# A change to a kernel

A Trainium2 kernel in raw Bass. Each change is traced through the code before it is run; then its result is given, and at the end why.

## The inputs

The reference program's inputs, by name, type and shape:

~~~text
x: float32 [32, 64, 512]
ctx_1024: float32 [32, 64, 128]
mask_SxS2_ff0: float32 [64, 64]
L0_attn_Wq_d: float32 [512, 12]
L0_attn_bq_d: float32 [12]
L0_attn_W_qk: float32 [12, 128]
L0_attn_b_qk: float32 [128]
L0_attn_Wkv_d: float32 [512, 4]
L0_attn_bkv_d: float32 [4]
L0_attn_Wv_u: float32 [4, 512]
L0_attn_bv_u: float32 [512]
L0_attn_Wo: float32 [512, 512]
L0_attn_bo: float32 [512]
L0_ffn_W_up: float32 [512, 512]
L0_ffn_gate_w: float32 [4, 512]
L0_ffn_expert_bias: float32 [4]
L0_ffn_lora_A: float32 [4, 8, 512]
L0_ffn_lora_B: float32 [4, 512, 8]
L1_attn_up_w: float32 [128, 512]
L1_attn_gate_w: float32 [128, 512]
L1_attn_local_point: float32 [128]
L1_attn_local_approx_output: float32 [512, 128]
L1_attn_fuse_weight: float32 [512, 128, 6]
L1_attn_discount_factor: float32 [6]
L1_attn_ffn_gate_w: float32 [1248, 512]
L1_attn_ffn_up_w: float32 [1248, 512]
L1_attn_ffn_down_w: float32 [512, 1248]
L1_xattn_Wq: float32 [64, 64]
L1_xattn_Wk: float32 [64, 64]
L1_xattn_Wv: float32 [64, 64]
L1_xattn_Wskip: float32 [64, 64]
L1_ffn_gate_w: float32 [512, 8]
L1_ffn_up_w: float32 [512, 1024]
L1_ffn_down_w: float32 [1024, 512]
L1_ffn_fc1_w: float32 [512, 256]
L1_ffn_fc2_w: float32 [256, 512]
L1_ffn_expert_w: float32 [256, 256]
L1_ffn_ln_gamma: float32 [512]
L1_ffn_ln_beta: float32 [512]
~~~

## The kernel

This version passes the check below. Parts that the changes do not touch are left out, as marked.

~~~python
import math
from contextlib import ExitStack
import concourse.bass as bass
from concourse import mybir
F32 = mybir.dt.float32
F16 = mybir.dt.float16
BF16 = mybir.dt.bfloat16
ALU = mybir.AluOpType
ACT = mybir.ActivationFunctionType
AX = mybir.AxisListType
NSEQ, S, D = 32, 64, 512
TOK = NSEQ * S
NT = TOK // 128
KB = D // 128
NC = 4
TC = NT // NC
# ... lines 17 to 64 left out
def wait_apart(eng, sem, value, marks):
    eng.wait_ge(sem, value)
    eng.sem_inc(marks, 1)
def norm_tile(nc, held, xn, t):
    return nc.vector.tensor_scalar(xn, held.X[:, t, :], held.mv[:, t, 0:1], held.rstd[:, t, 0:1],
# ... lines 70 to 78 left out
def rstd_chunk(nc, pool, held, c, stats, steps):
    pool.wait_ge(stats, (2 * TC + 1) * (c + 1))
    rstd_steps(nc, pool, held, slice(TC * c, TC * c + TC), steps)
def rstd_steps(nc, pool, held, tiles, steps):
    nc.gpsimd.tensor_scalar(held.ve[:, tiles], held.mv[:, tiles, 1], EPS, None, ALU.add).then_inc(held.rs_ready, 1)
# ... lines 84 to 110 left out
def update_tile(v, nc, held, c, i, ready, x_sum, scale, read, marks, credit=1):
    t = TC * c + i
    v.wait_ge(ready, t + 1)
    nc.vector.scalar_tensor_tensor(held.X[:, t, :], x_sum, 1.0 / scale, held.X[:, t, :],
                                   ALU.mult, ALU.add).then_inc(read, 1)
    stats_tile(v, nc, held, c, i, read, t + 1 + credit, marks)
def stats_tile(v, nc, held, c, i, read, read_at, marks):
    apart, stats = marks
    k = (2 * TC + 1) * c + 2 * i
    wait_apart(v, read, read_at, apart)
    nc.vector.bn_stats(held.st[:, i, :], held.X[:, TC * c + i, :]).then_inc(stats, 1)
    wait_apart(v, stats, k + 1, apart)
    nc.vector.bn_aggr(held.mvc[:, i, :], held.st[:, i, :]).then_inc(stats, 1)
    if i == TC - 1:
        v.wait_ge(stats, k + 2)
        nc.vector.tensor_scalar(held.mv[:, bass.ds(TC * c, TC), :], held.mvc[:], 1.0, None, ALU.mult).then_inc(stats, 1)
NU = 2 * TC
UH = H // 2
def soft_unit(nc, v, sems, bufs, u, slot, credit=0):
# ... lines 130 to 133 left out
    nc.vector.tensor_reduce(top[:, slot, :], scores, AX.X, ALU.max).then_inc(top_ready, 1)
# ... lines 135 to 142 left out
def transpose_unit(nc, pe, held, sems, p_t, prob, u, slot):
    exp_ready, pt_ready, t_ready = sems
    pe.wait_ge(exp_ready, u + 1)
    for b in range(2):
        pe.wait_ge(pt_ready, 2 * u + b + 1)
# ... lines 148 to 152 left out
def high_pt(nc, act, sems, pt, p_t, u, slot, credit=0):
    t_ready, v_ready, pt_high = sems
    for b in range(2):
        act.wait_ge(t_ready, 2 * u + b + 5)
        if b == 0:
            act.wait_ge(v_ready, u + 1 + credit)
        nc.scalar.activation(pt[0][:, slot, b, :], p_t[:, b, :], ACT.Copy, scale=PS).then_inc(pt_high, 1)
def low_pt(nc, v, pt_high, pt_ready, pt, p_t, u, slot):
    for b in range(2):
        v.wait_ge(pt_high, 2 * u + b + 1)
        nc.vector.scalar_tensor_tensor(pt[1][:, slot, b, :], p_t[:, b, :], PS, pt[0][:, slot, b, :],
                                       ALU.mult, ALU.subtract).then_inc(pt_ready, 1)
def stage_a(nc, held, a):
    with ExitStack() as es:
        def sb(name, shape, dt=F32):
            return es.enter_context(nc.sbuf_tensor("a_" + name, shape, dt))
        def sem(name):
            held.used_up.append(nc.alloc_semaphore("a_" + name))
            return held.used_up[-1]
        def pb(name, shape):
            return es.enter_context(nc.psum_tensor("a_" + name, shape, F32))
# ... lines 174 to 186 left out
        pt = [sb("pt_high", [128, 3, 2, D], F16), sb("pt_low", [128, 3, 2, D], F16)]
# ... lines 188 to 217 left out
        vb_clear, xn_ready, tr_ready, xt_ready, lat_ready, kf_ready, kh_ready, keys_ready, bd_ready, vt_ready, \
            vb_high, vb_ready, q_ready, q_high, q_low, s_ready, top_ready, m_ready, mx_ready, st_ready, exp_ready, \
            pt_high, pt_ready, v_ready, rec_ready, z_ready, zt_ready, zt_high, zt_low, o_ready, x_read, bn_ready, \
            stats, wc_high, wc_split, x_stats, bd_clear, bd_in, kq_clear, id_ready, pat, cast, wkq_ready, wqk_ready, wv_ready, \
            fold_ready, wvo_read, y_high, y_low, growth_ready, growth_exp, delta_ready, par_v, masks_ready, next_clear, kt_in, cd_in, next_high, next_ks, next_low, next_vb, par_a, par_b, par_c = (sem(n) for n in (
                "vb_clear", "xn_ready", "tr_ready", "xt_ready", "lat_ready", "kf_ready", "kh_ready", "keys_ready",
                "bd_ready", "vt_ready", "vb_high", "vb_ready", "q_ready", "q_high", "q_low", "s_ready", "top_ready",
                "m_ready", "mx_ready", "st_ready", "exp_ready", "pt_high", "pt_ready", "v_ready", "rec_ready",
                "z_ready", "zt_ready", "zt_high", "zt_low", "o_ready", "x_read", "bn_ready", "stats", "wc_high", "wc_split", "x_stats", "bd_clear", "bd_in",
# ... lines 227 to 229 left out
        wc_in = sem("wc_in")
        x_in = [sem(f"x_in_{q}") for q in range(NC)]
# ... lines 232 to 238 left out
        after = {N: [("P", NC - 1, 1), ("Y", NC - 1, 2)], N + 1: [("P", NC - 1, 2)]}
# ... lines 240 to 254 left out
        held.rs_steps = 4 * NC - 2
# ... lines 256 to 259 left out
        with nc.Block() as block:
            @block.sync
            def _(sp):
                def fetch(dst, src, signal):
                    sp.dma_start(dst, src).then_inc(signal, 16)
                def fetch_x(q):
                    fetch(held.X[:, TC * q:TC * q + TC, :],
# ... lines 267 to 308 left out
            def _(pool):
# ... lines 310 to 321 left out
                def rstd(c):
                    tiles = slice(TC * c, TC * c + TC)
                    pool.wait_ge(x_stats, 2 * TC * (c + 1))
                    nc.gpsimd.tensor_scalar(held.ve[:, tiles], held.mv[:, tiles, 1], EPS, None,
                                            ALU.add).then_inc(held.rs_ready, 1)
# ... lines 327 to 329 left out
                def low_p(n):
                    pool.wait_ge(pt_high, n + 1)
                    nc.gpsimd.tensor_tensor(pt[1][:, n % 3, :, :], ex[:, n % 2, :, :], pt[0][:, n % 3, :, :],
                                            ALU.subtract).then_inc(pt_ready, 1)
# ... lines 334 to 358 left out
                def rstd_next(c):
                    tiles = slice(TC * c, TC * c + TC)
                    pool.wait_ge(stats, TC * (c + 1))
                    nc.gpsimd.tensor_scalar(held.ve[:, tiles], held.mv[:, tiles, 1], EPS, None,
                                            ALU.add).then_inc(held.rs_ready, 1)
                    pool.wait_ge(held.rs_ready, 2 * NC + 2 * c + 1)
                    nc.gpsimd.tensor_tensor(held.rstd[:, tiles, 0], held.ve[:, tiles], held.mhalf[:, tiles],
                                            ALU.pow).then_inc(held.rs_ready, 1)
                halves = [(slice(64 * h, 64 * h + 64), h) for h in range(2)]
                bn, vn, cn = held.b_bd, held.b_vb, held.b_cd[:, 0, :, :]
                def next_step(m):
                    if m < 2:
                        nc.gpsimd.memset(vn[m], 0.0).then_inc(next_clear, 1)
                    elif m == 2:
                        pool.wait_ge(next_clear, 2)
                        pool.wait_ge(pt_ready, N - 12)
# ... lines 375 to 393 left out
                    elif m == 8:
                        pool.wait_ge(next_vb, 1)
                        pool.wait_ge(pt_ready, N - 2)
# ... lines 397 to 400 left out
                    else:
                        pool.wait_ge(pt_ready, N - 1)
# ... lines 403 to 409 left out
                for n in range(N):
# ... lines 411 to 417 left out
                    if n in (N - 6, N - 3):
                        rstd_next(0 if n == N - 6 else 1)
                rstd_next(2)
                pool.wait_ge(held.rs_ready, 4 * NC - 2)
            @block.vector
            def _(v):
                made = 0
                def step(ins):
                    nonlocal made
                    made += 1
                    ins.then_inc(cast, 1)
                def stats_x(c):
                    v.wait_ge(x_in[c], 16)
                    for i in range(TC):
                        nc.vector.bn_stats(xst[:, i, :], held.X[:, TC * c + i, :]).then_inc(x_stats, 1)
# ... lines 433 to 459 left out
                def values(c):
                    v.wait_ge(vt_ready, c + 1)
                    v.wait_ge(vb_clear, 4)
                    if c >= 2:
                        v.wait_ge(v_ready, 2 * TC * (c - 1))
# ... lines 465 to 468 left out
                    for h in range(2):
                        r = slice(64 * h, 64 * h + 64)
                        v.wait_ge(vb_high, 2 * c + h + 1)
                        nc.vector.tensor_tensor(vb[1][r, c % 2, :, h, 0:DL], vt[r], vb[0][r, c % 2, :, h, 0:DL],
                                                ALU.subtract).then_inc(vb_ready, 1)
# ... lines 474 to 478 left out
                def peak(n):
# ... lines 480 to 482 left out
                    nc.vector.tensor_reduce(top[:, n % 2, :], p_s[:].rearrange("p b (h k) -> p (b h) k", k=S),
                                            AX.X, ALU.max).then_inc(top_ready, 1)
                def norm_z(t):
                    c, i = t // TC, t % TC
                    sums = p_v[:, 0:2 * UH * (DL + 1)].rearrange("p (s h n) -> p s h n", s=2, n=DL + 1)
                    v.wait_ge(v_ready, 2 * t + 2)
                    nc.vector.reciprocal(rec[:], sums[:, :, :, DL]).then_inc(rec_ready, 1)
                    if c:
                        v.wait_ge(zt_ready, c)
                    v.wait_ge(rec_ready, t + 1)
                    nc.vector.tensor_tensor(z[:, i, :, :, :], sums[:, :, :, 0:DL],
                                            rec[:].rearrange("p s (h a) -> p s h a", a=1)
                                            .broadcast_to([128, 2, UH, DL]), ALU.mult).then_inc(z_ready, 1)
# ... lines 496 to 499 left out
                def update(c, i):
                    t = TC * c + i
                    v.wait_ge(o_ready, t + 1)
                    nc.vector.scalar_tensor_tensor(held.X[:, t, :], bank(("P" if c == NC - 1 else "O", c, i)), 1.0 / (AS * WS),
                                                   held.X[:, t, :], ALU.mult, ALU.add).then_inc(x_read, 1)
                def measure(c, i):
                    t = TC * c + i
                    v.wait_ge(x_read, t + 1)
                    nc.vector.bn_stats(held.st[:, i, :], held.X[:, t, :]).then_inc(bn_ready, 1)
                    v.wait_ge(bn_ready, t + 1)
                    nc.vector.bn_aggr(held.mv[:, t, :], held.st[:, i, :]).then_inc(stats, 1)
# ... lines 511 to 520 left out
                def latent_weights():
# ... lines 522 to 529 left out
                    nc.vector.tensor_scalar(held.kq_bias[:], kq_raw, held.ident[:, 96 + 2 * QL:97 + 2 * QL], AS,
                                            ALU.add, ALU.mult).then_inc(wkq_ready, 1)
                def query_weights():
                    qr = slice(96, 97 + 2 * QL)
                    step(nc.vector.tensor_scalar(wqk_s[qr, :, :], wqk_raw[qr, :, :], WS, None, ALU.mult))
                    v.wait_ge(cast, made)
# ... lines 536 to 541 left out
                    v.wait_ge(cast, made)
# ... lines 543 to 565 left out
                def split_bvo():
# ... lines 567 to 570 left out
                    v.wait_ge(cast, made)
                    nc.vector.scalar_tensor_tensor(held.bvo[:], bvo_h, held.ident[0:2, 1:2], bvo,
                                                   ALU.mult, ALU.subtract).then_inc(wvo_read, 1)
                def make_onehot():
                    v.wait_ge(par_c, 160)
                    v.wait_ge(pat, 17)
                    step(nc.vector.tensor_reduce(held.mask_b[:], sel_b, AX.X, ALU.add))
                    step(nc.vector.tensor_reduce(mask_top, mask4, AX.X, ALU.max))
                    for m in (0, 64):
                        step(nc.vector.tensor_tensor(held.onehot[:, m:m + 64], held.ident[:, 0:64], held.ident[:, 64:128],
                                                     ALU.add))
                    v.wait_ge(cast, made)
                    nc.vector.tensor_scalar(held.mask_bs[:], held.mask_b[:], AS, None, ALU.mult).then_inc(masks_ready, 1)
                    step(nc.vector.tensor_scalar(mask4, mask4, mask_top, DH ** 0.5 * XS * AS, ALU.subtract, ALU.mult))
                def make_masks():
                    v.wait_ge(cast, made)
                    step(nc.vector.tensor_copy(held.mk01[:], mask4))
                    v.wait_ge(cast, made)
                    step(nc.vector.tensor_tensor(mask_rest, mask4, held.mk01[:], ALU.subtract))
                    v.wait_ge(cast, made)
                    step(nc.vector.tensor_copy(held.mk01[64:128, :], mask_rest[64:128, :]))
                    step(nc.vector.tensor_copy(held.mk2[:], mask_rest))
                    v.wait_ge(cast, made)
# ... lines 594 to 620 left out
                def after_peak(c, j):
# ... lines 622 to 641 left out
                    if c == NC - 1:
                        for t in ((0, 1), (2, 3), (4, 5), (6,), (7,), (8,), (9,), (10, 11))[j]:
                            measure(t // TC, t % TC)
                        if j == 7:
                            update(c, 0)
                            measure(c, 0)
# ... lines 648 to 655 left out
                step(nc.vector.tensor_reduce(held.mask_a[:], sel_a, AX.X, ALU.add))
                step(nc.vector.tensor_reduce(sel_q, held.ident[:, 96 + QL:96 + 2 * QL], AX.X, ALU.add))
                step(nc.vector.tensor_reduce(held.sel_low[:], held.ident[:, 32:64], AX.X, ALU.add))
                nc.vector.tensor_copy(held.ident16[:], held.ident[:]).then_inc(id_ready, 1)
                v.wait_ge(cast, made)
                step(nc.vector.tensor_tensor(held.sel_low[:], held.sel_low[:], sel_q, ALU.add))
                step(nc.vector.tensor_scalar(not_q, sel_q, -1.0, 1.0, ALU.mult, ALU.add))
                v.wait_ge(cast, made)
# ... lines 664 to 684 left out
                for n in range(N + 2):
# ... lines 686 to 695 left out
                    if n == N + 1:
                        update(NC - 1, 1)
                        low_y(2)
                        measure(NC - 1, 1)
                update(NC - 1, 2)
                low_y(3)
                measure(NC - 1, 2)
                update(NC - 1, 3)
                measure(NC - 1, 3)
                v.wait_ge(stats, NT)
            @block.scalar
            def _(act):
# ... lines 708 to 759 left out
                def expo(n):
                    act.wait_ge(st_ready, n + 1)
                    if n >= 2:
                        act.wait_ge(pt_ready, n - 1)
                    nc.scalar.activation(ex[:, n % 2, :, :], p_st[:], ACT.Exp,
                                         scale=DL ** -0.5 / (AS * AS)).then_inc(exp_ready, 1)
                def high_p(n):
                    act.wait_ge(exp_ready, n + 1)
                    if n >= 3:
                        act.wait_ge(v_ready, n - 2)
                    nc.scalar.activation(pt[0][:, n % 3, :, :], ex[:, n % 2, :, :], ACT.Copy).then_inc(pt_high, 1)
# ... lines 771 to 822 left out
            def _(pe):
                def claim(use):
# ... lines 825 to 831 left out
                    if kind == "V":
                        pe.wait_ge(vb_ready, 2 * c + 2)
# ... lines 834 to 871 left out
                def turn_z(c):
                    pe.wait_ge(z_ready, TC * c + TC)
# ... lines 874 to 896 left out
                def turn_y(i):
                    pe.wait_ge(z_ready, TC * (NC - 1) + i + 1)
# ... lines 899 to 983 left out
                def attend(n):
                    c, i, slot = n // 8, n % 8 // 2, n % 2
                    pe.wait_ge(pt_ready, n + 1)
                    pe.wait_ge(vb_ready, 2 * c + 2)
                    if slot == 0 and n:
                        pe.wait_ge(z_ready, n // 2)
# ... lines 990 to 996 left out
                    last.then_inc(v_ready, 1)
# ... lines 998 to 1008 left out
                        latents(0, range(2, KB))
                    if use[0] == "Q" and use[2] == 1:
                        fold_bvo(range(2, 4))
                scores(0)
                keep_warm(7)
                turn_top(0)
                keep_warm(6)
                for use in second:
                    front(use)
                for n in range(N + 2):
                    if n == 7:
                        keep_warm(6)
                    if n + 1 < N:
                        scores(n + 1)
                    if n in TAIL:
                        keep_warm(TAIL[n])
                    if n >= 2:
                        attend(n - 2)
                    if n < N:
                        scores_t(n)
                        if n // 8 in (1, 2) and n % 8 in (4, 5):
                            keep_warm(2)
                        if n // 8 == NC - 1 and n % 8 == 3:
                            keep_warm(3)
                        for use in chunk_uses(n // 8, n % 8):
                            front(use)
                        keep_warm(WAITS.get(n, light(n // 8, n % 8)))
                    else:
                        for use in after[n]:
                            if use == ("P", NC - 1, 2):
                                keep_warm(5)
                            front(use)
                    if n + 1 < N:
                        turn_top(n + 1)
                    if n % 8 == 1 and n // 8 + 1 < NC and n < N:
                        latents(n // 8 + 1, range(2, KB))
                for use in final:
                    if use[0] == "P":
                        keep_warm(2)
                    front(use)
def part_b(nc, held, a, es):
    p = Part()
    if True:
        def sb(name, shape, dt=F32):
            return es.enter_context(nc.sbuf_tensor("b_" + name, shape, dt))
        def sem(name):
            return held.sems.enter_context(nc.semaphore("b_" + name))
        VC = 2 * (DH + 1)
        N = NC * NU
        xn, xt = held.d_xn, held.d_xt
        kt, bd, ks, cd, vb = held.b_kt, held.b_bd, held.b_ks, held.b_cd, held.b_vb
        top = sb("top", [128, 2, UH], BF16)
        prob = held.wf_hi[:, 0:8 * D].bitcast(F32).rearrange("p (b h k) -> p b h k", b=2, h=UH)
        pt = [w[:, 8 * D:12 * D].rearrange("p (b q n) -> p b q n", b=2, q=2) for w in (held.wf_hi, held.wf_lo)]
        rec = sb("rec", [128, 2, UH])
        o = held.wf_lo[:, 0:4 * D].bitcast(F32).rearrange("p (b k q h d) -> p b k q h d", b=2, k=KB, q=4, h=2)
# ... lines 1065 to 1074 stand in the diff
        VW = 8
        ctx_b = a["ctx"].rearrange("(b k) n -> k b n", k=S)
        rs_at = held.rs_steps = held.rs_steps + 2
        held.rs_c = rs_at
        held.rs_steps += 2 * NC
        held.b_done = v_ready, VW + N
        held.b_outputs = z_ready, N
        if True:
            def sync(sp):
                def fetch(c, i):
                    t, b = TC * c + i, i % 2
                    sp.wait_ge(bd_high, 2 * t - 2)
                    sp.wait_ge(ks_ready, 2 * t - 2)
                    for k in range(KB):
                        for g in range(2):
                            at = DH * (2 * k + g)
                            sp.dma_start(kt[64 * g:64 * g + 64, b, k, :],
                                         a["ctx_t"][at:at + DH, 128 * t:128 * t + 128]
                                         .rearrange("(a d) n -> a d n", a=1).broadcast_to([4, DH, 128])
                                         ).then_inc(kt_in[b], 16)
                    sp.wait_ge(vb_ready, VB * t + VB)
                    for h in range(2):
                        sp.dma_start(cd[64 * h:64 * h + 64, b, :, :],
                                     ctx_b[:, 2 * t:2 * t + 2, :]).then_inc(cd_in[b], 16)
                for i in range(2, TC):
                    fetch(0, i)
                for c in range(1, NC):
                    for i in range(TC):
                        fetch(c, i)
            def gpsimd(pool):
                late = slice(NT - TC, NT)
                nc.gpsimd.tensor_scalar(held.ve[:, late], held.mv[:, late, 1], EPS, None, ALU.add).then_inc(held.rs_ready, 1)
                pool.wait_ge(held.rs_ready, rs_at - 1)
                nc.gpsimd.tensor_tensor(held.rstd[:, late, 0], held.ve[:, late], held.mhalf[:, late],
                                        ALU.pow).then_inc(held.rs_ready, 1)
                pool.wait_ge(held.rs_ready, rs_at)
                nc.gpsimd.tensor_tensor(held.nmr[:], held.mv[:, :, 0], held.rstd[:, :, 0], ALU.mult).then_inc(nm_ready, 1)
                pool.wait_ge(nm_ready, 1)
                nc.gpsimd.tensor_scalar(held.nmr[:], held.nmr[:], -1.0, None, ALU.mult).then_inc(nm_ready, 1)
                pool.sem_inc(vb_ready, 3 * VB)
                pool.sem_inc(bd_ready, 5)
                def tile(c, i, fresh):
                    t, b = TC * c + i, i % 2
                    for h in range(2):
                        wait_apart(pool, vb_ready if h == 0 else bd_ready, VB * t + 2 * VB if h == 0 else 2 * t + 4,
                                   held.apart)
                        wait_apart(pool, ks_ready, 2 * t + h + 1, held.apart)
                        wait_apart(pool, bd_high, 2 * t + h + 1, held.apart)
                        nc.gpsimd.tensor_tensor(bd[1][:, h, :, 128 * i:128 * i + 128],
                                                ks.rearrange("p (k n) -> p k n", k=KB),
                                                bd[0][:, h, :, 128 * i:128 * i + 128],
                                                ALU.subtract).then_inc(bd_ready, 1)
                    made = VB * t + 2 * VB
                    if fresh:
                        wait_apart(pool, cd_in[b], 32 * (TC // 2 * c + i // 2), held.apart)
                    wait_apart(pool, bd_ready, 2 * t + 5, held.apart)
                    nc.gpsimd.tensor_scalar(cd[:, b, :, :], cd[:, b, :, :], AS, None, ALU.mult).then_inc(vb_ready, 1)
                    wait_apart(pool, vb_ready, made + 1, held.apart)
                    wait_apart(pool, v_ready, 2 * t + 2, held.apart)
                    halves = [(slice(64 * h, 64 * h + 64), h) for h in range(2)]
                    part = slice(2 * i, 2 * i + 2)
                    for r, h in halves:
                        nc.gpsimd.tensor_copy(vb[0][r, part, :, h, 0:DH],
                                              cd[r, b, :, :].rearrange("p b (g d) -> p b g d", g=G8)
                                              ).then_inc(vb_ready, 1)
                    for r, h in halves:
                        wait_apart(pool, vb_ready, made + 2 + h, held.apart)
# ... lines 1142 to 1147 stand in the diff
                def rstd_next(c):
                    tiles = slice(TC * c, TC * c + TC)
                    pool.wait_ge(stats, TC * c + TC)
                    pool.wait_ge(vb_ready, VB * (min(TC * c + 2 * TC, NT) + 2))
                    rstd_steps(nc, pool, held, tiles, held.rs_c + 2 * c)
                    pool.wait_ge(held.rs_ready, held.rs_c + 2 * c + 2)
                    nc.gpsimd.tensor_tensor(held.nmr[:, tiles], held.mv[:, tiles, 0], held.rstd[:, tiles, 0],
                                            ALU.mult).then_inc(held.nmr_ready, 1)
                    pool.wait_ge(held.nmr_ready, 2 * c + 1)
                    nc.gpsimd.tensor_scalar(held.nmr[:, tiles], held.nmr[:, tiles], -1.0, None,
                                            ALU.mult).then_inc(held.nmr_ready, 1)
# ... lines 1159 to 1165 stand in the diff
                    norm_tile(nc, held, xn[:, t % 2, :], t).then_inc(xn_ready, 1)
                def low_x(t):
                    tile = slice(128 * (t % TC), 128 * (t % TC) + 128)
                    v.wait_ge(hi_ready, t + 1)
                    nc.vector.scalar_tensor_tensor(xt[1][:, :, tile], p_x.rearrange("p (k n) -> p k n", k=KB),
                                                   XS, xt[0][:, :, tile], ALU.mult, ALU.subtract).then_inc(xt_ready, 1)
                def peak(n):
                    slot = n % 2
                    v.wait_ge(s_ready, n + 1)
                    if n >= 2:
                        v.wait_ge(sub_ready, n - 1)
                    nc.vector.tensor_reduce(top[:, slot, :],
                                            p_s[:, 2 * slot:2 * slot + 2, :].rearrange("p b (h k) -> p (b h) k", k=S),
# ... lines 1179 to 1184 stand in the diff
                    v.wait_ge(v_ready, VW + n + 1)
# ... lines 1186 to 1191 stand in the diff
                        rec[:, slot, :].rearrange("p (k q a) -> p k q a", k=KB, a=1).broadcast_to([128, KB, 4, DH]),
                        ALU.mult).then_inc(z_ready, 1)
                def add(t):
# ... lines 1195 to 1203 stand in the diff
                norm(0)
                norm(1)
                low_x(0)
                low_x(1)
                for n in range(-2, N + 2):
                    if n >= N - 2:
                        norm_o(n - 2)
                    if 0 <= n < N:
# ... lines 1212 to 1218 stand in the diff
                        p.c.low(v, 1)
                    if n == N - 1:
                        p.c.gate(v, 0)
                    if n + 2 < N:
# ... lines 1223 to 1230 stand in the diff
                    act.wait_ge(nm_ready, 2)
                    act.wait_ge(tr_ready, t - 1)
                    nc.scalar.activation(xn[:, t % 2, :], held.X[:, t, :], ACT.Identity, bias=held.nmr[:, t:t + 1],
                                         scale=held.rstd[:, t, 0:1]).then_inc(xn_ready, 1)
                def high_x(t):
                    tile = slice(128 * (t % TC), 128 * (t % TC) + 128)
                    act.wait_ge(tr_ready, t + 1)
                    if t >= TC:
                        act.wait_ge(s_ready, 2 * (t - TC) + 2)
                    nc.scalar.activation(xt[0][:, :, tile], p_x.rearrange("p (k n) -> p k n", k=KB),
                                         ACT.Copy, scale=XS).then_inc(hi_ready, 1)
                def high_keys(t):
                    tile = slice(128 * (t % TC), 128 * (t % TC) + 128)
                    if t >= 2:
                        act.wait_ge(kt_in[t % 2], 128 * (t // 2))
                    if t >= TC:
                        act.wait_ge(s_ready, 2 * (t - TC) + 2)
                    for h in range(2):
                        nc.scalar.activation(bd[0][:, h, :, tile], kt[:, t % 2, :, :], ACT.Copy,
                                             scale=held.mask_bs[:, h:h + 1]).then_inc(bd_high, 1)
                def keys(t, h):
                    act.wait_ge(bd_ready, 2 * t + 3 + h)
                    nc.scalar.activation(ks, kt[:, t % 2, :, :].rearrange("p k n -> p (k n)"), ACT.Copy,
                                         scale=held.mask_bs[:, h:h + 1]).then_inc(ks_ready, 1)
                def expo(n):
                    slot = n % 2
                    act.wait_ge(sub_ready, n + 1)
                    if n >= 2:
                        act.wait_ge(t_ready, 2 * n - 2)
                    nc.scalar.activation(prob[:, slot, :, :],
                                         p_s[:, 2 * slot:2 * slot + 2, :].rearrange("p b (h k) -> p (b h) k", k=S),
                                         ACT.Exp, scale=DH ** -0.5 / (XS * AS)).then_inc(exp_ready, 1)
                def high_p(n):
                    if n >= 2:
                        act.wait_ge(v_ready, VW + n - 1)
                    for b in range(2):
                        act.wait_ge(t_ready, 2 * n + b + 1)
                        nc.scalar.activation(pt[0][:, n % 2, b, :], p_t[:, b, :], ACT.Copy, scale=PS).then_inc(pt_high, 1)
                act.sem_inc(bd_high, 2)
                act.sem_inc(ks_ready, 2)
                high_x(0)
                high_x(1)
                high_keys(1)
                keys(1, 0)
                high_keys(2)
                for n in range(-2, N):
                    if n in (N - 6, N - 4):
                        p.c.norm(act, (n - N + 6) // 2)
                    if n >= 0:
                        high_p(n)
                    if 0 <= n + 1 < N:
                        expo(n + 1)
                    if n == N - 2:
                        p.c.high(act, 0)
                        p.c.high(act, 1)
# ... lines 1286 to 1296 left out
            def tensor(pe):
                pe.sem_inc(v_ready, VW)
# ... lines 1299 to 1338 left out
                def turn_p(n):
                    pe.wait_ge(exp_ready, n + 1)
                    for q in range(2):
                        if n:
                            pe.wait_ge(pt_ready, 2 * n + q - 1)
# ... lines 1344 to 1348 left out
                def attend(n):
                    slot, t = n % 2, n // 2
                    pe.wait_ge(pt_ready, 2 * n + 2)
                    pe.wait_ge(vb_ready, VB * t + 3 * VB)
                    if n:
                        pe.wait_ge(z_ready, n)
# ... lines 1355 to 1362 left out
                    last.then_inc(v_ready, 1)
# ... lines 1364 to 1393 left out
def part_c(nc, held, a, es):
    def sb(name, shape, dt=F32):
        return es.enter_context(nc.sbuf_tensor("c_" + name, shape, dt))
    def sem(name):
        return held.sems.enter_context(nc.semaphore("c_" + name))
# ... lines 1399 to 1412 left out
    xn_ready, t_ready, hi_ready, xt_ready, aux_ready, gated, zp_ready, zt_ready, zh_ready, zl_ready, zc_ready, ident_ready, lora_hi, \
        lora_lo, out_ready, updated, stats = (sem(n) for n in (
            "xn_ready", "t_ready", "hi_ready", "xt_ready", "aux_ready", "gated", "zp_ready", "zt_ready", "zh_ready",
            "zl_ready", "zc_ready", "ident_ready", "lora_hi", "lora_lo", "out_ready", "updated", "stats"))
# ... lines 1417 to 1419 left out
    held.rs_d = held.rs_steps - 2 * NC
    p = Part()
    p.stats, p.updated, p.zp_ready, p.xt_ready = stats, updated, zp_ready, xt_ready
# ... lines 1423 to 1428 left out
    def gpsimd(pool, weights):
        for c in range(NC):
# ... lines 1431 to 1433 left out
            rstd_chunk(nc, pool, held, c, stats, held.rs_d + 2 * c)
# ... lines 1435 to 1439 left out
    def gate(v, t):
        k = 4 * t
        v.wait_ge(aux_ready, t + 1)
        nc.vector.scalar_tensor_tensor(logit[:], p_aux(t)[:, 0:EX4], 1.0 / (XS * WS), held.ebias[:],
                                       ALU.mult, ALU.add).then_inc(gated, 1)
        v.wait_ge(gated, k + 1)
        nc.vector.tensor_reduce(top[:, 0:1], logit[:], AX.X, ALU.max).then_inc(gated, 1)
# ... lines 1447 to 1450 left out
        nc.vector.tensor_reduce(top[:, 1:2], pick[:], AX.X, ALU.max).then_inc(gated, 1)
# ... lines 1452 to 1459 left out
    def update(v, t):
        v.wait_ge(out_ready, t + 1)
        nc.vector.scalar_tensor_tensor(held.X[:, t, :], p_out(t), 1.0 / (XS * WS), held.X[:, t, :],
                                       ALU.mult, ALU.add).then_inc(updated, 1)
    def measure(v, t):
        stats_tile(v, nc, held, t // TC, t % TC, updated, t + 1, (held.apart, stats))
    def vector(v, norm_next, low_next):
# ... lines 1467 to 1470 left out
        for t in range(NT):
# ... lines 1472 to 1480 left out
            if t:
                measure(v, t - 1)
# ... lines 1483 to 1489 left out
        measure(v, NT - 1)
    def norm(act, t):
# ... lines 1492 to 1494 left out
        nc.scalar.activation(xn[:, t % 2, :], held.X[:, t, :], ACT.Identity, bias=held.nmr[:, t:t + 1],
# ... lines 1496 to 1594 left out
def part_d(nc, held, a, es, c_part):
    if True:
        def sb(name, shape, dt=F32):
            return es.enter_context(nc.sbuf_tensor(name, shape, dt))
        def sem(name):
            return held.sems.enter_context(nc.semaphore("d_" + name))
# ... lines 1601 to 1605 left out
        xn_ready, t_ready, hi_ready, xt_ready, up_ready, terms_in, sg_ready, keep_ready, val_ready, \
            hh_ready, h_ready, down_done, y_ready, y_read, stats = (sem(n) for n in (
                "xn_ready", "t_ready", "hi_ready", "xt_ready", "up_ready", "terms_in", "sg_ready",
                "keep_ready", "val_ready", "hh_ready", "h_ready", "down_done", "y_ready", "y_read", "stats"))
# ... lines 1610 to 1614 left out
        wd_high, wd_split, wf_split, wd_scaled = sem("wd_high"), sem("wd_split"), sem("wf_split"), sem("wd_scaled")
        wf_in = [sem(f"wf_in_{b}") for b in range(2)]
# ... lines 1617 to 1622 left out
        if True:
# ... lines 1624 to 1655 left out
            def gpsimd(pool):
                e = d.e
                for q in range(NP_F):
                    part = slice(PF * q, PF * q + PF)
                    pool.wait_ge(h_ready, DND + G6 + 2 + q if q < 5 else 2 * DND + G6 + 2 + q - 5)
                    split_piece(nc, pool, raw[:, q % 2, 0:PF], held.wf_hi[:, part], held.wf_lo[:, part],
                                wf_in[q % 2], 16 * (q // 2) + 16, wf_split, 3 * q, held.apart)
                pool.wait_ge(wf_split, 3 * NP_F)
                for c in range(NC - 1):
                    rstd_chunk(nc, pool, held, c, stats, held.rs_e + 2 * c)
            def gpsimd_last(pool):
                rstd_chunk(nc, pool, held, NC - 1, stats, held.rs_e + 2 * NC - 2)
            def vector(v):
# ... lines 1669 to 1726 left out
                def update_one(c, i):
                    update_tile(v, nc, held, c, i, y_ready, p_y[:, i, :], HS * WS, y_read, (held.apart, stats))
# ... lines 1729 to 1746 left out
                def add(i):
                    t = NT - TC + i
                    v.wait_ge(y_ready, t + 1)
                    nc.vector.scalar_tensor_tensor(held.X[:, t, :], p_y[:, i, :], 1.0 / (HS * WS), held.X[:, t, :],
                                                   ALU.mult, ALU.add).then_inc(y_read, 1)
                def measure(i):
                    stats_tile(v, nc, held, NC - 1, i, y_read, NT - TC + i + 2, (held.apart, stats))
                e.soft(v, 0)
                add(0)
                add(1)
                e.soft(v, 1)
                e.total(v, 0)
                add(2)
                add(3)
                measure(0)
                e.total(v, 1)
                for i in range(1, TC):
                    measure(i)
# ... lines 1765 to 1894 left out
def part_e(nc, held, a, es):
# ... lines 1896 to 1898 left out
    def sb(name, shape, dt=F32):
        return es.enter_context(nc.sbuf_tensor("e_" + name, shape, dt))
    def sem(name):
        return held.sems.enter_context(nc.semaphore("e_" + name))
# ... lines 1903 to 1922 left out
    clear, w_in, wkq_ready, wkq_in, m_ready, keys_ready, xn_ready, s_ready, top_ready, exp_ready, \
        vt_ready, den_ready, prob_ready, t_ready, pt_ready, o_ready, o_read, stats, w2_in, w2_ready, w2_copy, \
        w2_split = (sem(n) for n in (
            "clear", "w_in", "wkq_ready", "wkq_in", "m_ready", "keys_ready", "xn_ready", "s_ready", "top_ready",
            "exp_ready", "vt_ready", "den_ready", "prob_ready", "t_ready", "pt_ready", "o_ready",
            "o_read", "stats", "w2_in", "w2_ready", "w2_copy", "w2_split"))
    ctx_in = [sem(f"ctx_in_{b}") for b in range(4)]
    ctx_d = a["ctx"].rearrange("(t p) n -> p t n", p=128)
    halves = [slice(64 * s, 64 * s + 64) for s in range(2)]
    held.rs_e = held.rs_steps
# ... lines 1933 to 1957 left out
    def gpsimd(pool, last_rstd):
        for t in range(NT):
# ... lines 1960 to 1973 left out
            if t % TC == 0 and t >= 2 * TC:
                rstd_chunk(nc, pool, held, t // TC - 2, stats, held.rs_f + 2 * (t // TC - 2))
        for c in range(NC - 2, NC):
            rstd_chunk(nc, pool, held, c, stats, held.rs_f + 2 * c)
# ... lines 1978 to 1982 left out
    def soft(v, t):
# ... lines 1984 to 1987 left out
        nc.vector.tensor_reduce(top[:, b, :], score_banks(t).rearrange("p (j m) -> p j m", j=NJ), AX.X,
# ... lines 1989 to 1993 left out
    def update(v, t):
        v.wait_ge(o_ready, t + 1)
        nc.vector.tensor_tensor(held.X[:, t, :], p_o, held.X[:, t, :], ALU.add).then_inc(o_read, 1)
        stats_tile(v, nc, held, t // TC, t % TC, o_read, t + 1, (held.apart, stats))
# ... lines 1998 to 2050 left out
    def values(act, t):
# ... lines 2052 to 2054 left out
        nc.scalar.activation(pt[:, t % 2, :, :], held.p_y[:, 0:2, :], ACT.Copy).then_inc(pt_ready, 1)
# ... lines 2056 to 2098 left out
    def transposes(pe, t):
# ... lines 2100 to 2102 left out
        else:
            pe.wait_ge(pt_ready, t)
# ... lines 2105 to 2109 left out
    def output(pe, t):
# ... lines 2111 to 2113 left out
        pe.wait_ge(pt_ready, t + 1)
# ... lines 2115 to 2130 left out
    e.norm, e.soft, e.total, e.update, e.scores, e.fold_values, e.values, e.output, e.transposes = \
# ... lines 2132 to 2134 left out
def part_f(nc, held, a, out, es, e):
    if True:
        def sb(name, shape, dt=F32):
            return es.enter_context(nc.sbuf_tensor("f_" + name, shape, dt))
        def sem(name):
            return held.sems.enter_context(nc.semaphore("f_" + name))
# ... lines 2141 to 2154 left out
        xn_ready, t_ready, hi_ready, xt_ready, logit_ready, route_ready, \
            lat_ready, lat_hi, lat_lo, r_ready, r_read, up_ready, relu_ready, sq_ready, hh_ready, h_ready, \
            down_done, y_ready, y_read, y_steps, yrs_ready, normed, scaled, final, final_v, weighed, based = (sem(n) for n in (
# ... lines 2158 to 2161 left out
        stored = [sem(f"stored_{b}") for b in range(2)]
# ... lines 2163 to 2165 left out
        held.rs_f = held.rs_steps
        held.rs_steps += 2 * NC
        f = Part()
        if True:
# ... lines 2170 to 2182 left out
            def gpsimd(pool):
                for b in range(2):
                    pool.sem_inc(stored[b], 16)
                def finish(c):
                    wait_apart(pool, y_steps, 2 * TC * c + 2 * TC, held.apart)
                    nc.gpsimd.tensor_scalar(yve[:], ymv[:, :, 1], EPS, None, ALU.add).then_inc(yrs_ready, 1)
                    wait_apart(pool, yrs_ready, 2 * c + 1, held.apart)
                    nc.gpsimd.tensor_tensor(yrs[:], yve[:], held.mhalf[:, 0:TC], ALU.pow).then_inc(yrs_ready, 1)
                    for i in range(TC):
                        t = TC * c + i
                        wait_apart(pool, normed, t + 1, held.apart)
                        nc.gpsimd.tensor_tensor(y[:, i, :], y[:, i, :], held.gam[:], ALU.mult).then_inc(scaled, 1)
                        wait_apart(pool, scaled, 2 * t + 1, held.apart)
                        nc.gpsimd.tensor_tensor(y[:, i, :], y[:, i, :], held.bet[:], ALU.add).then_inc(scaled, 1)
                        wait_apart(pool, scaled, 2 * t + 2, held.apart)
                        nc.gpsimd.tensor_tensor(y[:, i, :], y[:, i, :], held.X[:, t, :], ALU.add).then_inc(final, 1)
# ... lines 2199 to 2201 left out
                for t in range(NT - TC, NT):
                    nc.gpsimd.tensor_tensor(held.X[:, t, :], held.X[:, t, :], held.bet[:], ALU.add).then_inc(based, 1)
                def root(pair):
                    tiles = slice(2 * pair, 2 * pair + 2)
                    pool.wait_ge(y_steps, 2 * (NT - TC) + 4 * pair + 4)
                    nc.gpsimd.tensor_scalar(yve[:, tiles], ymv[:, tiles, 1], EPS, None, ALU.add).then_inc(yrs_ready, 1)
# ... lines 2208 to 2212 left out
                for i in range(LP):
                    t = NT - TC + i
                    pool.wait_ge(normed, t + 1)
                    nc.gpsimd.tensor_tensor(y[:, i, :], y[:, i, :], held.X[:, t, :], ALU.add).then_inc(final, 1)
# ... lines 2217 to 2224 left out
            def vector(v):
# ... lines 2226 to 2237 left out
                def front(c):
                    wait_apart(v, logit_ready, c + 1, held.apart)
# ... lines 2240 to 2242 left out
                    nc.vector.tensor_tensor(route[:], top8[:, :, 0], top8[:, :, 1], ALU.add).then_inc(route_ready, 1)
# ... lines 2244 to 2260 left out
                def add_routed(c, tiles=range(TC)):
                    for i in tiles:
# ... lines 2263 to 2266 left out
                        nc.vector.scalar_tensor_tensor(y[:, i, :], p_y[:, i, :], 1.0 / (FS * WS), routed[:, i, :],
                                                       ALU.mult, ALU.add).then_inc(y_read, 1)
                def norm_out(c):
                    for i in range(TC):
                        wait_apart(v, y_read, TC * c + i + 2, held.apart)
                        nc.vector.bn_stats(yst[:, i, :], y[:, i, :]).then_inc(y_steps, 1)
                    for i in range(TC):
                        wait_apart(v, y_steps, 2 * TC * c + TC + i, held.apart)
# ... lines 2275 to 2317 left out
                for i in range(LP, TC):
                    v.wait_ge(weighed, i + 1)
                    nc.vector.scalar_tensor_tensor(y[:, i, :], y[:, i, :], yrs[:, i:i + 1], held.X[:, NT - TC + i, :],
                                                   ALU.mult, ALU.add).then_inc(final_v, 1)
# ... lines 2322 to 2451 left out
def share_buffers(nc, held, es):
    def sb(name, shape, dt=F32):
        return es.enter_context(nc.sbuf_tensor(name, shape, dt))
# ... lines 2455 to 2461 left out
    held.d_xn, held.d_xt, held.d_hid, held.d_sg, held.d_hf, held.d_term = xn, xt, hid, sg, hf, term
def stages_bcdef(nc, held, a, out):
    with ExitStack() as es:
        held.p_up = es.enter_context(nc.psum_tensor("p_up", [128, 4, D], F32))
        held.p_y = es.enter_context(nc.psum_tensor("p_y", [128, TC, D], F32))
        held.nmr = es.enter_context(nc.sbuf_tensor("nmr", [128, NT], F32))
        held.nmr_ready = held.sems.enter_context(nc.semaphore("nmr_ready"))
# ... lines 2469 to 2510 left out
def build(nc, a, out):
    held = Held()
    with ExitStack() as es:
        def sb(name, shape, dt=F32):
            return es.enter_context(nc.sbuf_tensor(name, shape, dt))
        held.sems = es
        held.used_up = []
        held.apart = es.enter_context(nc.semaphore("apart"))
        held.rs_ready = es.enter_context(nc.semaphore("rs_ready"))
        held.rs_steps = 0
        held.X = sb("X", [128, NT, D])
        held.mv = sb("mv", [128, NT, 2])
        held.st = sb("st", [128, TC, 6])
        held.mvc = sb("mvc", [128, TC, 2])
        held.ve = sb("ve", [128, NT])
        held.rstd = sb("rstd", [128, NT, 1])
        held.mhalf = sb("mhalf", [128, NT])
        held.ident = sb("ident", [128, 128])
        held.ones = sb("ones", [128, 128])
        held.onehot = sb("onehot", [128, 128], BF16)
        held.ident16 = sb("ident16", [128, 128], BF16)
        held.mask_a = sb("mask_a", [96, 8])
        held.mask_b = sb("mask_b", [128, 2])
        held.mask_bs = sb("mask_bs", [128, 2])
        held.mk01 = sb("mk01", [128, S], BF16)
        held.mk2 = sb("mk2", [128, S], BF16)
        held.nlp = sb("nlp", [128, 1])
        held.growth = sb("growth", [128, G6])
        held.gam = sb("gam", [128, D])
        held.bet = sb("bet", [128, D])
        held.ebias = sb("ebias", [128, EX4])
        held.rank = sb("rank", [128, EX4])
        held.wd_hi = sb("wd_hi", [128, DW], F16)
        held.wd_lo = sb("wd_lo", [128, DW], F16)
# ... lines 2545 to 2550 left out
        held.b_bd = [views["bd_" + n].rearrange("p (h k t) -> p h k t", h=2, k=KB) for n in ("high", "low")]
        held.b_vb = [views["vb_" + n].rearrange("p (b g h d) -> p b g h d", b=2 * TC, g=G8, h=2) for n in ("high", "low")]
        held.b_kt = views["kt"].bitcast(F32).rearrange("p (b k n) -> p b k n", b=2, k=KB)
        held.b_ks = views["ks"].bitcast(F32)
        held.b_cd = views["cd"].bitcast(F32).rearrange("p (a b n) -> p a b n", a=2, b=2)
        held.wd_raw = sb("wd_raw", [128, 2, PD])
        held.wd_in = [es.enter_context(nc.semaphore(f"wd_in_{b}")) for b in range(2)]
        held.wc_hi, held.wc_lo = (held.wd_hi[:, DW - n * CW:DW - n * CW + CW] for n in (2, 1))
        held.lora_raw = held.wd_hi[:, DW - 2 * CW - 2 * D:DW - 2 * CW].bitcast(F32)
        held.lora = held.wd_hi[:, DW - 2 * CW - 3 * D:DW - 2 * CW - 2 * D]
        if True:
            with ExitStack() as first:
                def sf(name, shape, dt=F32):
                    return first.enter_context(nc.sbuf_tensor(name, shape, dt))
# ... lines 2565 to 2573 left out
        held.wf_hi = sb("wf_hi", [128, FW], F16)
        held.wf_lo = sb("wf_lo", [128, FW], F16)
# ... lines 2576 to 2623 left out
~~~

## The check

Each version is built for the chip and then run in the instruction-level simulator with its race detector on. The run must end, and the outputs must be finite and agree with the reference within bounds. A version can fail by a data race, a semaphore race, a deadlock, NaN or inf, wrong values, a read of memory that it has not written, or a refusal by the build. The simulator fills memory that was never written with NaN and refuses most reads of bytes that still belong to an earlier tile.

## Change 1, to the kernel above

~~~diff
--- before.py
+++ after.py
@@ -1065,10 +1065,11 @@
         p_s, p_t, p_x, p_v = held.p_up, held.p_y[:, 0:2, :], held.p_y[:, 2, :], held.p_y[:, 3, :]
         vb_ready, xn_ready, tr_ready, hi_ready, xt_ready, bd_high, bd_ready, ks_ready, \
             s_ready, top_ready, sub_ready, exp_ready, t_ready, pt_high, pt_ready, v_ready, rec_ready, \
-            z_ready, x_ready, bn_ready, stats, nm_ready = (sem(n) for n in (
+            z_ready, x_ready, x_last, bn_ready, stats, nm_ready = (sem(n) for n in (
                 "vb_ready", "xn_ready", "tr_ready", "hi_ready",
                 "xt_ready", "bd_high", "bd_ready", "ks_ready", "s_ready", "top_ready", "sub_ready", "exp_ready", "t_ready",
-                "pt_high", "pt_ready", "v_ready", "rec_ready", "z_ready", "x_ready", "bn_ready", "stats", "nm_ready"))
+                "pt_high", "pt_ready", "v_ready", "rec_ready", "z_ready", "x_ready", "x_last", "bn_ready", "stats", "nm_ready"))
+        own = NT - TC
         kt_in = [sem(f"kt_in_{b}") for b in range(2)]
         cd_in = [sem(f"cd_in_{b}") for b in range(2)]
         VB = 5
@@ -1142,6 +1143,14 @@
                         nc.gpsimd.tensor_tensor(vb[1][r, part, :, h, 0:DH],
                                                 cd[r, b, :, :].rearrange("p b (g d) -> p b g d", g=G8),
                                                 vb[0][r, part, :, h, 0:DH], ALU.subtract).then_inc(vb_ready, 1)
+                    if t >= TC:
+                        add(t - TC, made + VB)
+                def add(t, values_done):
+                    pool.wait_ge(vb_ready, values_done)
+                    wait_apart(pool, z_ready, 2 * t + 2, held.apart)
+                    nc.gpsimd.tensor_tensor(held.X[:, t, :], held.X[:, t, :],
+                                            o[:, t % 2, :, :, :, :].rearrange("p k q h d -> p (k q h d)"),
+                                            ALU.add).then_inc(x_ready, 1)
                 tile(0, 1, False)
                 for i in range(2, TC):
                     tile(0, i, True)
@@ -1159,7 +1168,9 @@
                 for c in range(1, NC):
                     for i in range(TC):
                         tile(c, i, True)
-                    rstd_next(c - 1)
+                        if c >= 2 and i == 1:
+                            rstd_next(c - 2)
+                rstd_next(NC - 2)
                 rstd_next(NC - 1)
             def vector(v):
                 def norm(t):
@@ -1179,6 +1190,11 @@
                                             AX.X, ALU.max, negate=True).then_inc(top_ready, 1)
                 def low_p(n):
                     low_pt(nc, v, pt_high, pt_ready, pt, p_t, n, n % 2)
+                def added(t):
+                    if t < own:
+                        v.wait_ge(x_ready, t + 1)
+                    else:
+                        v.wait_ge(x_last, t - own + 1)
                 def norm_o(n):
                     slot, t = n % 2, n // 2
                     sums = p_v[:, 0:2 * KB * VC].rearrange("p (k q n) -> p k q n", k=KB, n=DH + 1)
@@ -1186,6 +1202,8 @@
                     nc.vector.reciprocal(rec[:, slot, :].rearrange("p (k q) -> p k q", k=KB),
                                          sums[:, :, :, DH]).then_inc(rec_ready, 1)
                     v.wait_ge(rec_ready, n + 1)
+                    if t >= 2:
+                        added(t - 2)
                     nc.vector.tensor_tensor(
                         o[:, t % 2, :, 2 * slot:2 * slot + 2, :, :].rearrange("p k q h d -> p k (q h) d"),
                         sums[:, :, :, 0:DH],
@@ -1195,9 +1213,9 @@
                     v.wait_ge(z_ready, 2 * t + 2)
                     nc.vector.tensor_tensor(held.X[:, t, :], held.X[:, t, :],
                                             o[:, t % 2, :, :, :, :].rearrange("p k q h d -> p (k q h d)"),
-                                            ALU.add).then_inc(x_ready, 1)
+                                            ALU.add).then_inc(x_last, 1)
                 def measure(t):
-                    v.wait_ge(x_ready, t + 1)
+                    added(t)
                     nc.vector.bn_stats(held.st[:, t % TC, :], held.X[:, t, :]).then_inc(bn_ready, 1)
                     v.wait_ge(bn_ready, t + 1)
                     nc.vector.bn_aggr(held.mv[:, t, :], held.st[:, t % TC, :]).then_inc(stats, 1)
@@ -1212,7 +1230,7 @@
                         low_p(n)
                     if 2 <= n < N - 2:
                         norm_o(n - 2)
-                    if n >= 2 and n % 2:
+                    if n % 2 and n // 2 - 1 >= own:
                         add(n // 2 - 1)
                     if n == N - 2:
                         p.c.low(v, 0)
@@ -1223,8 +1241,9 @@
                         peak(n + 2)
                     if n >= 0 and n % 2 == 0 and n // 2 + 2 < NT:
                         low_x(n // 2 + 2)
-                    if n >= 4 and n % 2 == 0:
-                        measure(n // 2 - 2)
+                    if n >= 6 and n % 2 == 0:
+                        measure(n // 2 - 3)
+                measure(NT - 2)
                 measure(NT - 1)
             def scalar(act):
                 def norm(t):
~~~

### Trace

1. The diff, hunk by hunk.
   - Names: semaphore `x_last` is added to both lists in the same place; `own = NT - TC` = 12.
   - `tile` on Pool ends with `add(t - TC, made + VB)` for t >= 4. The new Pool `add` reads X[t] and `o[t % 2]`, writes X[t] and increments `x_ready`.
   - `rstd_next(c - 2)` follows tile (c, 1) for c >= 2; then come `rstd_next(NC - 2)` and `rstd_next(NC - 1)`.
   - Vector gets `added(t)`: `x_ready` >= t+1 below 12, else `x_last` >= t-11.
   - `norm_o` waits `added(t - 2)` before it writes `o`.
   - Vector `add` signals `x_last`; `measure` waits `added(t)`.
   - Vector `add` runs only for tiles >= 12.
   - `measure(n // 2 - 3)` runs from n = 6, with an extra `measure(NT - 2)` at the end.

2. Names and operands. NT = 16, TC = 4, N = 32, VB = 5, VW = 8. `add` and `added` are defined before any call of theirs. Pool's operands are X[:, t, :] and the F32 view `o` in `held.wf_lo`, both SBUF, 512 elements per partition from partition 0. No PSUM operand is involved, so the Trainium skill's rule that GpSimd cannot touch PSUM is kept.

3. Coverage. Pool tiles 4..15 call add 0..11. Vector's condition `n % 2 and n // 2 - 1 >= own` gives add(12), (13), (14), (15) at n = 27, 29, 31, 33. Every tile is added once. `x_ready` is raised by Pool alone up to 12 and `x_last` by Vector alone up to 4, so no threshold mixes increments of two engines.

4. Pool's own wait: does `pool.wait_ge(vb_ready, values_done)` ever stick? vb_ready starts with `pool.sem_inc(vb_ready, 3 * VB)` = 15. Each tile adds 1 + 2 + 2 = 5. Tile 1 has made = 15 and ends at 20. Tile 4 has made = 30 and add waits for 35, exactly the count after that tile; tile 15 waits for 90. Always reachable.

5. Reads in Pool `add`: is `o` complete? It waits z_ready >= 2t+2, and `norm_o(2t+1)` makes that increment. First: add(0) in tile 4 waits for 2. Middle: add(5) in tile 9 waits for 12. Last: add(11) in tile 15 waits for 24. Both halves of `o[t % 2]` are written by then.

6. X[t] before Pool writes it. Its readers are `norm(t)` on Scalar and, for tiles 0 and 1, Vector's `norm`. Their results go through xn_ready, the transposes, the scores and the attends to `v_ready`, on which `norm_o` waits before z_ready. The chain orders those reads before Pool's write.

7. Reuse of `o`: can Vector overwrite a slot that Pool still reads? norm_o for tile t writes slot t % 2, last read by add(t-2). `added(t - 2)` precedes the write. Tile 2 waits x_ready 1; tile 13 (n = 28) waits x_ready 12; tile 14 (n = 30) waits x_last 1, made at n = 27; tile 15 (n = 32) waits x_last 2, made at n = 29. Each slot is released in time.

8. Does that wait form a cycle? norm_o(2t) stands at Vector n = 2t+2 and needs Pool tile t+2. That Pool tile waits v_ready 2(t+2)+2, i.e. units up to 2t-3, which need norm_o only up to 2t-4. Its keys wait on Scalar `keys(t+2, h)`. The printed Scalar prologue already issues `keys(1, 0)` and `high_keys(2)` before n = -2; the loop calls are in left-out lines 1286 to 1296. Continuing that lead places keys(t+2, 1) near n = 2t, where expo(2t+1) needs only peak(2t+1) from Vector n = 2t-1. This link is likely but not fully visible.

9. Tile t's add on Pool waits norm_o(2t-7), at Vector n = 2t-5. Vector there has passed at most peak(2t-4) (tile t-2), so it needs no later Pool tile. For cd, `fetch` waits vb_ready VB*t + VB, the end of tile t-2's values, which precede that tile's add. No circle closes here.

10. `measure`. Even n = 6..32 gives 0..13, then 14 and 15 follow: 16 in order, so `bn_ready` and `stats` keep their t+1 counts. measure(3) at n = 12 waits x_ready 4, from Pool tile 7. measure(11) at n = 28 waits 12, from tile 15, whose scores (unit 30) peak at n = 28 just before. measure(12) at n = 30 waits x_last 1; measure(14) waits 3 (n = 31); measure(15) waits 4 (n = 33). All are met.

11. `rstd_next` placement.
   - c = 0 follows tile 9: stats 4 needs Vector n = 12, hence keys up to tile 7, already supplied; vb_ready 50 against 60.
   - c = 1 follows tile 13: stats 8 needs n = 20, whose peak(22) is tile 11; 70 against 80.
   - c = 2 follows tile 15: stats 12, 90 against 90.
   - c = 3 waits stats 16.
   The order 0, 1, 2, 3 is kept, so rs_ready steps `held.rs_c + 2 * c` and nmr_ready 2c+1 still match. While Pool stands after tile 9, tile 10 is needed only beyond n = 12. Part c's norms at Scalar n = 26 and 28 use chunk 0, produced well before.

12. Overwritten mv, rstd and nmr: chunk 0's old values are read by part b norms of tiles 0..3. measure(t) runs after x_ready t+1, which follows those reads through step 6's chain; rstd_next waits for stats. The moves are later than before, so the reads are covered.

13. After part b: `held.b_outputs = z_ready, N`. A waiter on 32 follows norm_o(26), which waited x_ready 12, so all Pool reads of `o` are finished. Consumers of X see stats, then nmr_ready, which follow x_ready or x_last.

14. Pool neighbours: before its own add, the next `tile` touches bd, ks, cd and vb, never X or `o`; an add still running can meet only its first bd subtraction, which starts at partition 0 like the add. The skill warns that consecutive Pool instructions do not order the cores against each other; that subtraction shares no bytes with the add, and before the second one, cd and vb Pool waits for `bd_ready` counts that its own subtractions make after the add.

15. Weighing. No fault was found. The riskiest access is Vector's rewrite of `o[t % 2]` while Pool reads it, closed by `added(t - 2)` in `norm_o`. The remaining uncertainty is Scalar's unseen key order and any unseen use of `x_ready`. A pass is expected.

Verdict before the run: it passes the check (chance of passing: 86 in 100).

### Result

The version passed the check. It also gave the right result on a Trainium2 chip.

## Why change 1 passed

A near version failed with a data race:

~~~text
RaceCondition: Single-core race (core 0)
WRITE(wf_lo) without proper synchronization with prior op READ(wf_lo) which is Pool instruction #214, but this WRITE is only synchronized with Pool instructions through #207.
Prior Instruction I-4360 :  PL TensorTensor out=[dt.float32@X_set+5632:[[8192, 128], [1, 512]]] in=[dt.float32@X_set+5632:[[8192, 128], [1, 512]], dt.float32@wf_lo_set+512:[[4624, 128], [1, 512]]] op=AluOpType.add  update:S[b_x_ready]++1
[cut]
~~~

From that version to this one (the hunks that bear on the fault; 2 others are left out):

~~~diff
--- before.py
+++ after.py
@@ -1066,8 +1066,9 @@
         vb_ready, xn_ready, tr_ready, hi_ready, xt_ready, bd_high, bd_ready, ks_ready, \
             s_ready, top_ready, sub_ready, exp_ready, t_ready, pt_high, pt_ready, v_ready, rec_ready, \
-            z_ready, x_ready, bn_ready, stats, nm_ready = (sem(n) for n in (
+            z_ready, x_ready, x_last, bn_ready, stats, nm_ready = (sem(n) for n in (
                 "vb_ready", "xn_ready", "tr_ready", "hi_ready",
                 "xt_ready", "bd_high", "bd_ready", "ks_ready", "s_ready", "top_ready", "sub_ready", "exp_ready", "t_ready",
-                "pt_high", "pt_ready", "v_ready", "rec_ready", "z_ready", "x_ready", "bn_ready", "stats", "nm_ready"))
+                "pt_high", "pt_ready", "v_ready", "rec_ready", "z_ready", "x_ready", "x_last", "bn_ready", "stats", "nm_ready"))
+        own = NT - TC
         kt_in = [sem(f"kt_in_{b}") for b in range(2)]
         cd_in = [sem(f"cd_in_{b}") for b in range(2)]
@@ -1188,4 +1191,9 @@
                 def low_p(n):
                     low_pt(nc, v, pt_high, pt_ready, pt, p_t, n, n % 2)
+                def added(t):
+                    if t < own:
+                        v.wait_ge(x_ready, t + 1)
+                    else:
+                        v.wait_ge(x_last, t - own + 1)
                 def norm_o(n):
                     slot, t = n % 2, n // 2
@@ -1196,5 +1204,5 @@
                     v.wait_ge(rec_ready, n + 1)
                     if t >= 2:
-                        v.wait_ge(x_ready, t - 1)
+                        added(t - 2)
                     nc.vector.tensor_tensor(
                         o[:, t % 2, :, 2 * slot:2 * slot + 2, :, :].rearrange("p k q h d -> p k (q h) d"),
@@ -1206,7 +1214,7 @@
                     nc.vector.tensor_tensor(held.X[:, t, :], held.X[:, t, :],
                                             o[:, t % 2, :, :, :, :].rearrange("p k q h d -> p (k q h d)"),
-                                            ALU.add).then_inc(x_ready, 1)
+                                            ALU.add).then_inc(x_last, 1)
                 def measure(t):
-                    v.wait_ge(x_ready, t + 1)
+                    added(t)
                     nc.vector.bn_stats(held.st[:, t % TC, :], held.X[:, t, :]).then_inc(bn_ready, 1)
                     v.wait_ge(bn_ready, t + 1)
~~~

The easiest place to break is Vector's rewrite of `o[t % 2]` in `norm_o` while Pool's new `add(t - 2)` still reads that slot. The line that protects it is `added(t - 2)`, which counts `x_ready` for tiles below 12 and `x_last` for the rest, so each counter has one incrementing engine.

The near version had the wait too, as `v.wait_ge(x_ready, t - 1)`, but Vector's own `add` also raised `x_ready`. For tile 13 the wait asks for 12. Eleven Pool adds, 0 to 10, plus Vector's `add(12)` (n = 27) already make 12, so the wait at n = 28 could pass without Pool's `add(11)`.

The message fits: the Pool read has X offset 5632 = 11 × 512 and `wf_lo` offset 512, slot 1, which is tile 11. The message, cut short here, does not show the writer, so tile 13's `norm_o` is the likely one; the write is ordered only through Pool #207, not #214. With separate counters, tile 13 waits for `x_ready` 12, which only Pool can supply.

The rule, that a count shared by two engines does not show which of them arrived where a later increment from one can stand in for a missing one from the other, follows from the code, and the message confirms it. The diff of change 1 also moves `rstd_next(0)` and `rstd_next(1)`; those calls use neither `o` nor `x_ready`.

The trace in hindsight. Step 7 decided it, with step 3's remark that "no threshold mixes increments of two engines"; together they close exactly the race the near version met. Recounted and right: adds 0 to 11 on Pool and 12 to 15 on Vector, `vb_ready` 35 and 90, `v_ready` 2t+6 as units up to 2t-3, and measures 0 to 13 in the loop. Step 8 rested partly on left-out lines for the order of Scalar's keys, and step 15 kept open any unseen use of `x_ready`. The simulator's pass settles both for the checker, and the separate chip run gave right values there.

To carry over. When part of a sequence of adds moves to another engine, check every wait on the old counter: if both engines raise it, find whether a later increment from one can stand in for a missing one from the other, here at the boundary tile 11 to 13.
